# A change to a kernel

A Trainium2 kernel in raw Bass. Each change is traced through the code before it is run; then its result is given, and at the end why.

## The inputs

From the reference program:

~~~python
kernel_name = 'mk_gnn_ffn_d1_gnn_r32_9a3ad0'
~~~

The reference program's inputs, by name, type and shape:

~~~text
x: float32 [10000, 512]
src: int32 [10000]
dst: int32 [10000]
L0_gnn_Ws: float32 [8, 512, 64]
L0_gnn_Wb: float32 [8, 64]
L0_gnn_a_w: float32 [8, 128]
L0_gnn_a_b: float32 [8]
L0_ffn_w_up: float32 [64, 512]
L0_ffn_w_down: float32 [512, 64]
~~~

## The kernel

This version passes the check below. Parts that the changes do not touch are left out, as marked.

~~~python
import itertools
from contextlib import ExitStack
import concourse.bass as bass
from concourse import mybir
ALU = mybir.AluOpType
ACT = mybir.ActivationFunctionType
AX = mybir.AxisListType
F32 = mybir.dt.float32
F32R = mybir.dt.float32r
BF16 = mybir.dt.bfloat16
I32 = mybir.dt.int32
I8 = mybir.dt.int8
ONES8 = 2.36942783e-38
P = 128
# ... lines 15 to 21 left out
def wait(eng, sem, value):
    if isinstance(value, int) and value <= 0:
        return
    eng.wait_ge(sem, value)
class Chain:
    def __init__(self, eng, sem):
        self.eng, self.sem, self.base, self.n = eng, sem, 0, 0
    def mark(self, ins):
        ins.then_inc(self.sem, 1)
        self.n += 1
        return self.base + self.n
    def need(self, mark):
        self.eng.wait_ge(self.sem, mark)
    def link(self, ins):
        self.need(self.mark(ins))
# ... lines 37 to 42 left out
def build(nc, x, src, dst, Ws, Wb, a_w, a_b, w_up, w_down, out):
    N, D = x.shape
    H, _, DH = Ws.shape
    F = w_up.shape[0]
    E = src.shape[0]
    C = D // P
    ET = 80
    EP = E // ET
    GR = 4
    NG = ET // GR
# ... lines 53 to 55 left out
    NT = 80
# ... lines 57 to 59 left out
    SW = H + 2
    NQ = NT // 2
    QS = 4
    YS = 8
    FS = 4
    XO = 7
    XS = 32
    XI = 8
# ... lines 68 to 73 stand in the diff
    rows = nc.dram_tensor("edge_rows", (P * ET, RW), F32, kind="Internal").ap()
    dst_table = nc.dram_tensor("dst_table", (N, H), F32, kind="Internal").ap()
    src_table = nc.dram_tensor("src_table", (N, SW), F32, kind="Internal").ap()
    last_tail = nc.dram_tensor("last_tail", (N - P * (N // P), 1), I32, kind="Internal").ap()
    with ExitStack() as ctx:
        def sb(name, shape, dt=F32):
            return ctx.enter_context(nc.sbuf_tensor(name, shape, dt))
        def sem(name):
            return ctx.enter_context(nc.semaphore(name))
# ... lines 83 to 89 stand in the diff
        identB = sb("identB", [P, P], BF16)
        shift = sb("shift", [P, P])
        before = sb("before", [P, P])
        inv_d = sb("inv_d", [P, P])
# ... lines 94 to 101 left out
        prod = sb("prod", [P, C, H, DH])
        Whi = sb("Whi", [P, C, D], F32R)
# ... lines 104 to 118 left out
        neg_a = sb("neg_a", [P, ET])
        neg_b = sb("neg_b", [P, ET])
# ... lines 121 to 123 left out
        gcol = sb("gcol", [P, ET])
        gates = sb("gates", [P, NG, H, GR + 1])
        headeq = sb("headeq", [P, ET])
        headcnt = sb("headcnt", [P, 1])
        fx = sb("fx", [P, 8])
        fix_idx = sb("fix_idx", [P, 1], I32)
        last_sb = sb("last_sb", [P, NB], I32)
        last_end = sb("last_end", [P, 2], I32)
# ... lines 132 to 148 stand in the diff
        xg_more = sb("xg_more", [P, MORE, D])
        sdst = sb("sdst", [P, TB, GR, H])
        ssrc = sb("ssrc", [P, TB, GR, SW])
        xn = sb("xn", [P, 2, D])
        score = sb("score", [P, 2, H, GR + 1])
        mrun = sb("mrun", [P, 2, H, GR + 1])
        expin = sb("expin", [P, 2, 2, H, GR])
        wc = sb("wc", [P, 2, 2, H, GR + 1])
        den = sb("den", [P, 2, H, GR + 1])
        vbuf = sb("vbuf", [P, 2, D])
        carry = sb("carry", [P, 2, D])
        row = sb("row", [P, 2, GR, RW])
        mB = sb("mB", [P, H, P])
        dB = sb("dB", [P, 2, P])
# ... lines 163 to 175 left out
        asum = sb("asum", [P, 2])
# ... lines 177 to 181 left out
        dn_t = sb("dn_t", [P, C, F], BF16)
        upT = sb("upT", [P, C, F], BF16)
        dnT = sb("dnT", [F, D], BF16)
# ... lines 185 to 248 left out
        stats_done = sem("stats_done")
# ... lines 250 to 255 left out
        x_got2 = [sem(f"x_got2_{i}") for i in range(XS)]
        src_got = [[sem(f"src_got{i}_first"), sem(f"src_got{i}_rest")] for i in range(2)]
        dst_got = [sem(f"dst_got{i}") for i in range(2)]
        normed = sem("normed")
        scored = sem("scored")
        exped = sem("exped")
        t2_done = sem("t2_done")
        hi2_done = sem("hi2_done")
        lo2_done = sem("lo2_done")
        mm_done = sem("mm_done")
        v_done = sem("v_done")
# ... lines 267 to 269 left out
        aux_ready = sem("aux_ready")
        aux_done = sem("aux_done")
        most_done = sem("most_done")
        mB_ready = sem("mB_ready")
        tern_ready = sem("tern_ready")
# ... lines 275 to 291 left out
        h_ready = sem("h_ready")
        ht_ready = sem("ht_ready")
        ht_copied = sem("ht_copied")
        dn_done = sem("dn_done")
# ... lines 296 to 301 stand in the diff
        block = ctx.enter_context(nc.Block())
        DOWN, STD = range(2)
        HLAG, OLAG = 2, 3
        counts = misc_ps[1][:, 256:256 + NB]
        off_ps = misc_ps[1][:, 384:385]
        dn_ps = bank_pair[1:3]
        up_ps, ht_ps = bank[6], bank[7]
        def behind(s, lag, n, i, m):
            return (s - lag) // n if isinstance(s, int) else (YS // n) * i + (m - lag) // n
# ... lines 311 to 324 left out
        def x_sem(t):
            if t < XO:
                return XS - XO + t, 32
            if t < XO + XS:
                return t - XO, 16
            if t < XA:
                return t - XO - XS, 32
            j = (t - XA) % XS
            return j, 16 * (1 + (t - XA) // XS + 1 + (j < XI or j >= XS - XO))
        def flat(ap, i):
            return ap[:, i * D:(i + 1) * D]
        def x_slot(t):
            if t < XO:
                return (vbuf[:, 0, :], carry[:, 0, :], vbuf[:, 1, :], carry[:, 1, :], row[:, 1, 0, 0:D], row[:, 1, 1, 0:D], row[:, 1, 2, 0:D])[t]
            if XO + XS <= t < XA:
                return x_in[:, (t - XO - XS) // 2, (t - XO - XS) % 2, :]
            i = t - XO if t < XO + XS else (t - XA) % XS
            if i == 0:
                return xg_more[:, 0, :]
            if i < 9:
                return xg[:, (i - 1) // GR, (i - 1) % GR, :]
            if i < 14:
                return xg_more[:, i - 8, :]
            if i == 14:
                return qT[:].rearrange("p k d -> p (k d)").bitcast(F32)
            if i == 15:
                return hq[:].rearrange("p a k f -> p (a k f)")
            if i < 18:
                return flat(mB[:].rearrange("p h q -> p (h q)"), i - 16)
            if i < 20:
                return (tailrow, fixrow)[i - 18][:, 0:D]
            if i < 24:
                return prod[:, i - 20, :, :].rearrange("p h d -> p (h d)")
            if i < 28:
                return Wsb[:, i - 24, :, :].rearrange("p h d -> p (h d)")
            if i < 30:
                return flat(awb[:].rearrange("p h d -> p (h d)"), i - 28)
# ... lines 362 to 367 stand in the diff
            return ap.rearrange("p (h d) -> p h d", h=H)
        def over(ap, n):
            return ap.unsqueeze(2).to_broadcast([P, H, n])
        @block.sync
        def _(sp):
            def load(tile, slot, got):
                pair = x_in[:, slot, :, :] if got is x_got1 else y_pair(slot)[:, :, 0:D]
                if isinstance(tile, int) and tile == NT - 2:
# ... lines 376 to 388 left out
            sp.dma_start(src_i[0:EP, :], src.rearrange("(p t) -> p t", t=ET)).then_inc(idx_in, 16)
            sp.dma_start(nxt_i[0:EP - 1, :], dst[1:1 + (EP - 1) * ET].rearrange("(p t) -> p t", t=ET)).then_inc(idx_in, 16)
            sp.dma_start(nxt_i[EP - 1:EP, 0:ET - 1], dst[1 + (EP - 1) * ET:E].rearrange("(p t) -> p t", p=1)).then_inc(idx_in, 16)
            sp.dma_start(prv_i[1:EP, :], dst2[0:EP - 1, ET - 1:ET], allow_slow_non_contiguous=True).then_inc(idx_in, 16)
# ... lines 393 to 418 left out
            sp.wait_ge(normed, XA)
# ... lines 420 to 426 left out
            sp.dma_start(rows_v[:, ET - GR:ET - 2, :], row[:, 1, 0:GR - 2, :]).then_inc(rows_out[1], 16)
            sp.wait_ge(most_done, 2)
            sp.dma_start(rows_v[:, ET - 2, :], row[:, 1, GR - 2, :]).then_inc(rows_out[1], 16)
            sp.wait_ge(group_done, NG)
            sp.dma_start(rows_v[:, ET - 1, :], row[:, 1, GR - 1, :]).then_inc(rows_out[1], 16)
            sp.wait_ge(last_ready, 1)
            sp.dma_start(last_tail.rearrange("n o -> o n"), last_sb[P - 1:P, FULL:NB]).then_inc(tail_put, 16)
            for q in range(3, YS):
                if q == 3:
                    sp.wait_ge(normed, ET)
                if q == 6:
                    sp.wait_ge(rows_out[0], 16 * (NG // 2))
# ... lines 439 to 459 left out
        def _(gp):
# ... lines 461 to 467 left out
            gp.iota(edge_no[:], [[1, ET]], base=0, channel_multiplier=ET).then_inc(consts_set, 1)
# ... lines 469 to 479 left out
            for c in range(C):
                gp.wait_ge(W_in[c], 16)
                gp.tensor_tensor(prod2[:, c, :, :], Wsb[:, c, :, :], awb[:, :, DH:2 * DH], ALU.mult).then_inc(prod2_ready, 1)
            def gather_x(t):
                gp.indirect_dma_start(x_slot(t), None, x, bass.IndirectOffsetOnAxis(ap=gather_i[:, t // GR, 1, t % GR:t % GR + 1], axis=0),
                                      bounds_check=lim_nodes, oob_is_err=False).then_inc(x_got2[x_sem(t)[0]], 16)
            def gather_src(G, b):
                for r in range(GR):
                    gp.indirect_dma_start(ssrc[:, G % TB, r, :], None, src_table, bass.IndirectOffsetOnAxis(ap=gather_i[:, G, 1, r:r + 1], axis=0),
                                          bounds_check=lim_nodes, oob_is_err=False).then_inc(src_got[b][r > 0], 16)
# ... lines 490 to 498 left out
            for c in range(C):
                w = Wsb[:, c, :, :].rearrange("p h d -> p (h d)")
                gp.tensor_tensor(w, w, vbuf[:, 0, :], ALU.add).then_inc(shifted, 1)
            gp.wait_ge(gcol_ready, 1)
            ch.link(gp.memset(gates[:], -BIG))
            gp.tensor_copy(gates[:, :, :, 1:GR + 1],
                           gcol[:].rearrange("p (g s) -> p g s", s=GR).unsqueeze(2).to_broadcast([P, NG, H, GR])).then_inc(gates_ready, 1)
# ... lines 506 to 513 left out
            gp.tensor_tensor(Wlo[:], Wsb[:].rearrange("p c h d -> p c (h d)"), Whi[:].bitcast(F32), ALU.subtract).then_inc(Wlo_ready, 1)
            gp.wait_ge(Wlo_ready, 1)
            gp.wait_ge(shifted, C)
            for n in range(GR + XO):
                gp.wait_ge(lo1_done, 8 + 2 * (len(early) + n))
                if n >= GR:
                    gp.wait_ge(x_got2[x_sem(n - GR)[0]], 16)
                gp.sem_inc(pool_gate, 1)
                gather_x(XO + 24 + n if n < GR else n - GR)
            for j in range(XI):
                gp.wait_ge(lo1_done, NT - XI + j + 1)
                if j % GR == GR - 1:
                    gp.wait_ge(sq1_done, NT - XI + j + 1)
                gp.wait_ge(x_got2[j], 16)
# ... lines 528 to 538 left out
            for G in range(2, NG):
                b = G % 2
                wait(gp, scored, G - TB + 1)
                wait(gp, normed, (G - TB + 1) * GR)
                gp.wait_ge(src_got[b][0], 16 * (G // 2))
                gp.wait_ge(src_got[b][1], 16 * (GR - 1) * (G // 2))
# ... lines 545 to 548 left out
                for t in range(XA + 11 * (G - 2) // 6, XA + 11 * (G - 1) // 6):
                    gp.wait_ge(normed, t - (XS if t >= XA + XS else XA - XO) + 1)
                    gp.wait_ge(x_got2[x_sem(t)[0]], x_sem(t)[1] - 16)
                    gp.sem_inc(pool_gate, 1)
                    gather_x(t)
            gp.wait_ge(normed, XA + 20)
            ch.link(gp.memset(fixrow[:], 0.0))
            gp.wait_ge(rows_out[0], 16 * (NG // 2))
            gp.wait_ge(rows_out[1], 16 * (NG // 2 - 1) + 16 * 3)
# ... lines 558 to 566 left out
            for q in range(NQ):
                a = q % YS
                gp.wait_ge(x_got4[a], 16 * (q // YS) + 16)
                wait(gp, y_ready, q - FS + 1)
# ... lines 571 to 574 left out
                for k in range(2):
                    where = last_sb[:, 2 * q + k:2 * q + k + 1] if q < NQ - 1 else last_end[:, k:k + 1]
                    gp.indirect_dma_start(y_pair(a)[:, k, :], None, rows, bass.IndirectOffsetOnAxis(ap=where, axis=0),
                                          compute_op=ALU.add, bounds_check=lim_rows, oob_is_err=False).then_inc(rg_got[q % FS], 16)
        @block.scalar
        def _(act):
            def high1(t, b, r):
                act.wait_ge(t1_done, t + 1)
                act.activation(xThi[:, b, :, r * P:(r + 1) * P], xt_ps[r].rearrange("p (c n) -> p c n", c=C),
                               ACT.Copy).then_inc(hi1_done, 1)
            def scores1(g, b):
                act.wait_ge(s1_done, g + 1)
                wait(act, back_done, g - 1)
                act.activation(s_sb[:, b, :], sc_ps[b][0:4 * H, :], ACT.Copy).then_inc(s1_copied, 1)
            def group1(g, b):
                more, last = not isinstance(g, int) or g + 1 < NG1, x_in[:, 2 * (1 - b) + 1, 1, :]
                def col(tab):
                    return tab[:, bass.ds(g + 1, 1)]
                if more:
                    for r in range(GR):
                        wait(act, s1_done, g)
                        high1(GR * (g + 1) + r, 1 - b, r)
                        if r == GR - 2:
                            act.activation(junk[:, 0, :], last, ACT.Identity, accum_out=col(xsum)).then_inc(sum1_done, 1)
                    act.wait_ge(sum1_done, g + 2)
                    act.activation(col(xneg), col(xsum), ACT.Copy, scale=-1.0 / D).then_inc(neg1_done, 1)
                if not isinstance(g, int) or g >= 0:
                    scores1(g, b)
                if more:
                    act.wait_ge(neg1_done, g + 2)
                    act.activation(junk[:, 1, :], last, ACT.Square, bias=col(xneg), accum_out=col(xsq)).then_inc(sq1_done, GR)
# ... lines 606 to 608 left out
            for c in range(C):
                group1(2 + c, c % 2)
                act.wait_ge(shifted, c + 1)
                act.activation(Whi[:, c, :], Wsb[:, c, :, :].rearrange("p h d -> p (h d)"), ACT.Copy).then_inc(Whi_ready, 1)
            with act.Fori(1 + C // 2, NG1 // 2 - 1) as i:
                group1(2 * i, 0)
                group1(2 * i + 1, 1)
            group1(NG1 - 2, 0)
            act.wait_ge(var_ready, 1)
            act.activation(stdT[:], varT[:], ACT.Sqrt, bias=epsT[:]).then_inc(std1_ready, 1)
            group1(NG1 - 1, 1)
            act.activation(warm[:, 0:1], epsT[:], ACT.Exp)
# ... lines 621 to 634 stand in the diff
                act.activation(wc[:, G % 2, :, :, 1:GR + 1], expin[:, G % 2, :, :, :], ACT.Exp).then_inc(exped, 1)
            def distances(t):
                if t % GR == 0:
                    wait(act, onehot_ready, t // GR)
                act.activation(apart[:, t % GR, 0:P], iota[:], ACT.Abs, bias=neg_a[:, t:t + 1]).then_inc(apart_done, 1)
                act.activation(apart[:, t % GR, P:P + NB], iota[:, 0:NB], ACT.Abs, bias=neg_b[:, t:t + 1]).then_inc(apart_done, 1)
            def onehots(G):
                act.wait_ge(apart_done, 2 * GR * (G + 1))
                wait(act, onehot_used, G)
                act.activation(onehot[:], apart, ACT.Relu, bias=1.0, scale=-1.0).then_inc(onehot_ready, 1)
# ... lines 645 to 673 stand in the diff
            act.wait_ge(cross_in, 2)
            act.activation(ab[:], ab_in[:], ACT.Exp).then_inc(cross_exp, 1)
            act.activation(warm[:, 1:2], epsT[:], ACT.Sqrt)
            def step(s, m, i=None):
                def on(q):
                    return not isinstance(q, int) or 0 <= q < NQ
                q0, a0, q1, a1, q2 = s, m % YS, s - 1, (m - 1) % YS, s - HLAG
                def square(k):
                    return act.activation(sq_tile(k), y_pair(a0)[:, k, 0:D], ACT.Square, bias=y_pair(a0)[:, k, D:D + 1],
                                          accum_out=sqsum[:, a0, k:k + 1])
                def turned(k):
                    act.wait_ge(qt_ready, 2 * q1 + k + 1)
                    act.activation(qT[:, k, :], bank_pair[0][:, k, :], ACT.Copy, bias=-MAGIC).then_inc(qt_copied[k], 1)
                if on(q1):
                    act.wait_ge(qs_ready, q1 + 1)
                    for k in range(2):
                        act.activation(qm_tile(a1 % 2, k), yc_tile(a1 % 2, k), ACT.Copy, bias=MAGIC,
                                       scale=qsc_up[:, a1 % 2, k:k + 1]).then_inc(qm_ready[k], 1)
# ... lines 692 to 694 left out
                if on(q1):
                    wait(act, up_done, q1)
# ... lines 697 to 701 left out
                if on(q0):
                    act.wait_ge(sq_done, q0 + 1)
                    act.activation(top[:, (a0 + 1) % 2, STD, :], sqsum[:, a0, :], ACT.Sqrt, bias=epsT[:], scale=1.0 / D).then_inc(std_ready, 1)
                if on(q1):
                    act.wait_ge(sup_ready, q1 + 1)
                    wait(act, h_ready, q1)
# ... lines 708 to 719 left out
        def _(pe):
            pe.wait_ge(consts_set, 4)
            def turn1(t, r, slot, loads):
                if r % 2 == 0:
                    pe.wait_ge(x_got1[slot], loads)
                wait(pe, lo1_done, t - GR + 1)
                for c in range(C):
                    mm = pe.transpose(xt_ps[r][:, c * P:(c + 1) * P], x_in[:, slot, r % 2, c * P:(c + 1) * P], identF[:])
                mm.then_inc(t1_done, 1)
            def group1(g, b, loads):
# ... lines 730 to 733 left out
                if back:
                    pe.wait_ge(s1_copied, g)
                    wait(pe, kept, g - 2)
                if not isinstance(g, int) or 0 <= g < NG1:
                    pe.wait_ge(hi1_done, GR * (g + 1))
                    pe.wait_ge(lo1_done, GR * (g + 1))
                    wait(pe, s1_copied, g - 1)
                    for k, part in enumerate((xThi, xTlo)):
                        for c in range(C):
                            mm = pe.matmul(sc_ps[b][0:4 * H, :], wparts[:, c, :], part[:, b, c, :],
                                           start=(k == 0 and c == 0), stop=(k == 1 and c == C - 1))
                    mm.then_inc(s1_done, 1)
                if back:
                    for r in range(GR):
                        mm = pe.matmul(misc_ps[1 - b][:, r * 2 * H:(r + 1) * 2 * H], s_sb[:, 1 - b, r * P:(r + 1) * P],
                                       fold2[:], start=True, stop=True)
                    mm.then_inc(back_done, 1)
            group1(-1, 1, 16)
            pe.wait_ge(idx_ready, 1)
            for c in range(C):
                pe.wait_ge(W_in[c], 16)
                mm = pe.matmul(misc_ps[1], inv_d[:], Wsb[:, c, :, :].rearrange("p h d -> p (h d)"), start=(c == 0), stop=(c == C - 1))
            mm.then_inc(Wmean_ready, 1)
            pe.wait_ge(wsum_ready, 1)
            for c in range(C):
                mm = pe.matmul(misc_ps[0][:, 0:2 * H], inv_d[:], wts[:, c, :], start=(c == 0), stop=(c == C - 1))
            mm.then_inc(wmean_ready, 1)
            pe.wait_ge(wts_ready, 1)
            group1(0, 0, 16)
            group1(1, 1, 32)
            with pe.Fori(1, NG1 // 2 - 1) as i:
                group1(2 * i, 0, 16 * i + 16)
                group1(2 * i + 1, 1, 16 * i + 32)
# ... lines 767 to 778 stand in the diff
                for c in range(C):
                    mm = pe.transpose(xt_ps[r % 2][:, c * P:(c + 1) * P], xn[:, r % 2, c * P:(c + 1) * P], identF[:])
                mm.then_inc(t2_done, 1)
            def count(G, first, final):
                pe.wait_ge(onehot_ready, G + 1)
                for r in range(GR):
                    mm = pe.matmul(counts, onehot[:, r, 0:P], onehot[:, r, P:P + NB],
                                   start=(first and r == 0), stop=(final and r == GR - 1))
# ... lines 787 to 839 stand in the diff
            pe.matmul(xt_ps[0], cmask[:], tailrow[:, 0:D], start=True, stop=True)
            pe.matmul(sc_ps[0][:, 0:H], cmask[:], tailrow[:, D:D + H], start=True, stop=True)
            pe.matmul(sc_ps[0][:, H:2 * H], shift[:], gm[:], start=True, stop=True).then_inc(aux_done, 1)
            pe.wait_ge(fix_ready, 1)
            pe.wait_ge(tern_ready, 2)
            def step(s, m):
                def on(q):
                    return not isinstance(q, int) or 0 <= q < NQ
                q1, b1, q2, b2 = s - 1, (m - 1) % 2, s - HLAG, (m - HLAG) % 2
                if on(q1):
                    for k in range(2):
                        wait(pe, qt_copied[k], q1)
                        pe.wait_ge(qm_ready[k], q1 + 1)
                        for c in range(C):
                            mm = pe.transpose(bank_pair[0][:, k, c * P:(c + 1) * P], qm_tile(b1, k)[:, c * P:(c + 1) * P], identF[:])
                        mm.then_inc(qt_ready, 1)
                if on(q2):
                    pe.wait_ge(h_ready, q2 + 1)
                    wait(pe, ht_copied, q2)
                    for k in range(2):
                        mm = pe.transpose(ht_ps[:, k * P:(k + 1) * P], hq[:, b2, k, :], identF[:])
                    mm.then_inc(ht_ready, 1)
                if on(q1):
                    wait(pe, relu_ready, q1)
                    for k in range(2):
                        pe.wait_ge(qt_copied[k], q1 + 1)
                        for c in range(C):
                            mm = pe.matmul(up_ps[:, k * F:(k + 1) * F], qT[:, k, c * P:(c + 1) * P], upT[:, c, :],
                                           start=(c == 0), stop=(c == C - 1))
                    mm.then_inc(up_done, 1)
                if on(q2):
                    pe.wait_ge(ht_copied, q2 + 1)
                    wait(pe, o_ready, q2 - 1)
                    for k in range(2):
                        mm = pe.matmul(dn_ps[b2][:, k, :], hqT[:, b2, k * P:(k + 1) * P], dnT[:], start=True, stop=True)
                    mm.then_inc(dn_done, 1)
# ... lines 876 to 881 left out
                step(s, s % YS)
        @block.vector
        def _(ve):
# ... lines 885 to 890 stand in the diff
            ve.memset(den[:], 0.0)
            ve.memset(wc[:], 0.0)
            ve.memset(hq[:], 0.0)
            ve.memset(row[:, :, :, D:DEN], 0.0)
            ch.mark(ve.memset(row[:, 1, GR - 1, 0:D], 0.0))
            def tile1(g, t, b, r, slot, loads):
                if r % 2 == 0:
                    ve.wait_ge(x_got1[slot], loads)
                if r < GR - 1:
                    ve.bn_stats(bn_all[:, bass.ds(g, 1), r, :].rearrange("p o s -> p (o s)"), x_in[:, slot, r % 2, :]).then_inc(stats_done, 1)
                ve.wait_ge(hi1_done, t + 1)
                view = (slice(None), b, slice(None), slice(r * P, (r + 1) * P))
                ve.tensor_tensor(xTlo[view], xt_ps[r].rearrange("p (c n) -> p c n", c=C), xThi[view].bitcast(F32),
                                 ALU.subtract).then_inc(lo1_done, 1)
            def keep1(g, b):
                ve.wait_ge(back_done, g + 1)
                ve.tensor_copy(raw_s[:, bass.ds(GR * g, GR), :].rearrange("p t s -> p (t s)"),
                               misc_ps[b][:, 0:GR * 2 * H]).then_inc(kept, 1)
            def group1(g, b, loads):
                for r in range(GR):
                    if not isinstance(g, int) or g + 1 < NG1:
                        wait(ve, s1_done, g)
# ... lines 913 to 925 left out
            ve.tensor_scalar(gcol[:, 1:ET], gcol[:, 1:ET], 1.0, BIG, ALU.subtract, ALU.mult).then_inc(gcol_ready, 1)
# ... lines 927 to 944 left out
            ch.link(ve.tensor_tensor(p0, p0, heads(wbb[:]), ALU.mult))
            ch.link(ve.tensor_reduce(const_s[:], p0, AX.X, ALU.add))
            ch.mark(ve.tensor_tensor(const_s[:], const_s[:], abb[:], ALU.add))
            ve.wait_ge(wmean_ready, 1)
            ch.link(ve.tensor_tensor(wts[:], wts[:], misc_ps[0][:, 0:2 * H].unsqueeze(1).to_broadcast([P, C, 2 * H]),
                                     ALU.subtract))
            ch.link(ve.tensor_copy(wparts[:, :, 0:2 * H], wts[:]))
            ve.tensor_tensor(wparts[:, :, 2 * H:4 * H], wts[:], wparts[:, :, 0:2 * H].bitcast(F32),
                             ALU.subtract).then_inc(wts_ready, 1)
            ve.wait_ge(Wmean_ready, 1)
            ve.scalar_tensor_tensor(vbuf[:, 0, :], wbb[:], 1.0 / D, misc_ps[1], ALU.mult, ALU.subtract).then_inc(shift_ready, 1)
            group1(0, 0, 16)
            group1(1, 1, 32)
# ... lines 958 to 965 stand in the diff
            half_a, half_b = (bn_all[:, :, :, 3 * k + 1] for k in range(2))
# ... lines 967 to 974 stand in the diff
            ch.link(ve.reciprocal(rstdT[:], stdT[:]))
            ch.link(ve.tensor_tensor(stdT[:], rstdT[:], rstdT[:], ALU.mult))
# ... lines 977 to 992 stand in the diff
            ch.link(ve.tensor_scalar(neg_a[:], dst_f[:], 0.5, 1.0 / FULL, ALU.add, ALU.mult))
            ch.link(ve.tensor_scalar(neg_a[:], neg_a[:], 0.5, MAGIC, ALU.subtract, ALU.add))
            ch.link(ve.tensor_scalar(neg_a[:], neg_a[:], MAGIC, float(P - 1), ALU.subtract, ALU.min))
# ... lines 996 to 1001 stand in the diff
            ch.mark(ve.tensor_tensor(fx[:, 1:2], prv_i[:], dst_i[:, 0:1], ALU.is_equal))
            ch.mark(ve.tensor_tensor(fx[:, 2:3], nxt_i[:, ET - 1:ET], dst_i[:, 0:1], ALU.not_equal))
            ch.link(ve.tensor_scalar(fx[:, 3:4], headcnt[:], ET - 0.5, None, ALU.is_lt))
            ch.link(ve.tensor_tensor(fx[:, 4:5], fx[:, 2:3], fx[:, 3:4], ALU.max))
            ch.link(ve.tensor_tensor(fx[:, 5:6], fx[:, 4:5], fx[:, 1:2], ALU.mult))
            ch.link(ve.tensor_scalar(fx[:, 5:6], fx[:, 5:6], 1.0, -float(FAR), ALU.subtract, ALU.mult))
            ch.link(ve.tensor_tensor(fx[:, 6:7], fx[:, 0:1], headcnt[:], ALU.add))
            ch.link(ve.scalar_tensor_tensor(fix_idx[:], fx[:, 6:7], 1.0, fx[:, 5:6], ALU.subtract, ALU.add))
            ch.mark(ve.tensor_copy(dB[:, 0, :], last.to_broadcast([P, P])))
            ch.mark(ve.tensor_copy(dB[:, 1, :], first.to_broadcast([P, P])))
            ve.wait_ge(ffw_in, 32)
# ... lines 1013 to 1028 stand in the diff
                m = mrun[:, b, :, :]
                ve.wait_ge(src_got[b][0], 16 * turn + 16)
                ve.wait_ge(src_got[b][1], 16 * (GR - 1) * turn + 16 * (GR - 1))
                ve.wait_ge(dst_got[b], 16 * GR * turn + 16 * GR)
                ch.mark(ve.tensor_copy(score[:, b, :, 0], mrun[:, 1 - b, :, GR]))
                mark = ch.mark(ve.tensor_tensor(s, sdst[:, q, :, :].rearrange("p s h -> p h s"),
                                                ssrc[:, q, :, 0:H].rearrange("p s h -> p h s"), ALU.add))
# ... lines 1036 to 1048 left out
                ve.tensor_tensor(expin[:, b, 1, :, :], expin[:, b, 1, :, :], m[:, :, 1:GR + 1], ALU.subtract).then_inc(scored, 1)
                yield
            def weights(G, turn, b):
# ... lines 1052 to 1065 left out
                ve.tensor_tensor(both, both, rd[:, b, :, :].unsqueeze(1).to_broadcast([P, 2, H, GR]), ALU.mult).then_inc(w_ready, 1)
                yield
                wait(ve, rows_out[b], 16 * turn)
                ch.mark(ve.tensor_copy(row[:, b, :, RUN:RW].rearrange("p s h -> p h s"), mrun[:, b, :, 1:GR + 1]))
                ch.mark(ve.tensor_copy(row[:, b, :, DEN:RUN].rearrange("p s h -> p h s"), den[:, b, :, 1:GR + 1]))
                yield
            def fold(t, b, r, small, last):
                prev = row[:, b, r - 1, 0:D] if r > 0 else row[:, 1 - b, GR - 1, 0:D]
                if r >= GR - 2 and last:
                    ve.wait_ge(most_done, r - GR + 3)
                elif r > 0:
                    ch.need(fold.mark)
                if isinstance(t, int) and t < 2:
                    ve.wait_ge(normed, 2 * t + 2)
# ... lines 1080 to 1088 stand in the diff
                ve.wait_ge(v_done, t + 1)
                fold.mark = ch.mark(ve.scalar_tensor_tensor(row[:, b, r, 0:D], carry[:, r % 2, :], 1.0, vbuf[:, r % 2, :],
                                                            ALU.mult, ALU.add, accum_out=rowsum[:, b, r:r + 1]))
                def means(lo):
                    ch.need(fold.mark)
                    return ve.tensor_scalar(row[:, b, lo:r + 1, D], rowsum[:, b, lo:r + 1], -1.0 / D, None, ALU.mult)
                if r == GR - 1:
                    means(r if last else 0).then_inc(group_done, 1)
                elif r >= GR - 3 and last:
# ... lines 1098 to 1100 left out
            mlast, dlast = mrun[:, 1, :, GR], den[:, 1, :, GR]
            def early_cross():
                yield
                ve.wait_ge(aux_done, 4)
# ... lines 1105 to 1113 left out
                ve.tensor_tensor(wq_in[:], mlast, gm[:], ALU.subtract).then_inc(cross_in, 1)
                yield
            def early_last():
                ve.wait_ge(counts_done, 1)
                ve.tensor_tensor_scan(counted[:], ones, counts, 0.0, ALU.mult, ALU.add).then_inc(counted_ready, 1)
# ... lines 1119 to 1129 left out
                ve.tensor_scalar(last_sb[:], counted[:], float(FAR), None, ALU.add).then_inc(last_ready, 1)
                yield
            def group(G, turn, b, q, last=False):
                small = itertools.chain(early_last(), early_cross()) if last else scores(G + 1, turn + b, 1 - b, (q + 1) % TB)
                for r in range(GR):
                    if r == 2 and not last:
                        for _ in small:
                            pass
                        small = weights(G + 1, turn + b, 1 - b)
                    if r == 0:
                        ve.wait_ge(w_ready, G + 1)
                        wait(ve, group_done, G)
                    plain = (r == 2 and not last) or (r == 0 and isinstance(G, int) and G == 0)
# ... lines 1143 to 1149 stand in the diff
            ch.mark(ve.tensor_scalar(qsc[:], wsc[:], 1.0 / QMAX, None, ALU.mult))
            ch.link(ve.tensor_scalar(whalf[:, 1, :], wsc[:], -0.5, None, ALU.mult))
            ch.link(ve.tensor_scalar(tern[0:F, :], up_sb[:], whalf[0:F, 1, 0:1], None, ALU.is_lt))
            ch.link(ve.scalar_tensor_tensor(up_t[:], up_sb[:], whalf[0:F, 0, 0:1], tern[0:F, :], ALU.is_gt, ALU.subtract))
            dn2, dt2 = dn_sb[:].rearrange("p c f -> p (c f)"), dn_t[:].rearrange("p c f -> p (c f)")
            ch.link(ve.tensor_scalar(tern[:, 0:C * F], dn2, whalf[:, 1, 1:2], None, ALU.is_lt))
            ch.link(ve.scalar_tensor_tensor(dt2, dn2, whalf[:, 0, 1:2], tern[:, 0:C * F], ALU.is_gt, ALU.subtract))
            ve.sem_inc(aux_ready, 1)
            ve.wait_ge(gates_ready, 1)
            for part in (scores(0, 0, 0, 0), weights(0, 0, 0)):
# ... lines 1160 to 1166 stand in the diff
                ch.enter(i - 1, 20 * TB)
                for k in range(TB):
                    group(TB * i - 2 + k, 2 * i - 1 + k // 2, k % 2, (k + 2) % TB)
            ch.leave(NG // TB - 1)
            group(NG - 2, NG // 2 - 1, 0, 2)
            group(NG - 1, NG // 2 - 1, 1, 3, last=True)
            ve.wait_ge(group_done, NG)
# ... lines 1174 to 1176 left out
            ch.link(ve.tensor_tensor(heads(tailrow[:, 0:D]), heads(row[:, 1, GR - 1, 0:D]), over(tailrow[:, D:D + H], DH), ALU.mult))
            ve.sem_inc(aux_ready, 1)
            ve.wait_ge(aux_done, 5)
# ... lines 1180 to 1183 left out
            ve.tensor_tensor(ab_in[:, 1, :], gmax, mtot[:], ALU.subtract).then_inc(cross_in, 1)
# ... lines 1185 to 1198 left out
            def step(s, m, i=None):
# ... lines 1200 to 1206 left out
                if on(q0):
                    ve.wait_ge(rg_got[a0 % FS], 32 * behind(s, 0, FS, i, m) + 32)
                    wait(ve, qm_ready[1], q0 - 1)
# ... lines 1210 to 1219 left out
                if on(q3):
                    ve.wait_ge(dn_done, q3 + 1)
                    wait(ve, o_out[a3 % 2], 16 * behind(s, OLAG, 2, i, m))
# ... lines 1223 to 1232 left out
                if on(q2):
                    wait(ve, ht_ready, q2 - 1)
                    ch.need(mk["inv"])
                    ve.scalar_tensor_tensor(hq[:, a2 % 2, :, 0:F], hid[:, :, 0:F], QMAX,
                                            v[:, DOWN, :].unsqueeze(2).to_broadcast([P, 2, F]), ALU.mult, ALU.mult).then_inc(h_ready, 1)
# ... lines 1238 to 1244 left out
                if on(q2):
                    ve.wait_ge(ht_ready, q2 + 1)
                    wait(ve, dn_done, q2 - 1)
                    ve.tensor_scalar(hqT[:, m % 2, :], ht_ps[0:F, 0:2 * P], MAGIC, MAGIC, ALU.add, ALU.subtract).then_inc(ht_copied, 1)
# ... lines 1249 to 1256 left out
            ve.wait_ge(normed, ET)
# ... lines 1258 to 1282 left out
~~~

## The check

Each version is built for the chip and then run in the instruction-level simulator with its race detector on. The run must end, and the outputs must be finite and agree with the reference within bounds. A version can fail by a data race, a semaphore race, a deadlock, NaN or inf, wrong values, a read of memory that it has not written, or a refusal by the build. The simulator fills memory that was never written with NaN and refuses most reads of bytes that still belong to an earlier tile. The race detector takes semaphore waits and drains, with what follows from them, as order. Queue order serves between TensorE's matmuls and transposes, except in the row-tile case below; on another engine it does not order a compute instruction's write after an earlier compute instruction's read, whatever the distance. It also counts as data races, when nothing orders them, two engines on one PSUM bank and 32-partition quadrant, reads included; two matmuls from different row tiles of one tiling mode into one bank and quadrant; and two Pool instructions in which different Q7 cores both read or both write the same 16 partitions, the cores being counted from each operand's start partition. A wait on an engine's compute instruction covers its earlier compute instructions. Most reads of SBUF or PSUM bytes last written under another tensor's name are refused, padding included.

## Change 1, to the kernel above

~~~diff
--- before.py
+++ after.py
@@ -68,6 +68,7 @@
     TB = 4
     XA = XO + XS + XI
     MORE = 6
+    OWN = GR
     NB = FULL + TN
     NG1 = NT // GR
     assert EP * ET == E and H * DH == D and C * P == D and FULL == NT - 2
@@ -83,7 +84,7 @@
         bank_pair = [ctx.enter_context(nc.psum_tensor(f"bank_pair{i}", [P, 2, 512], F32)) for i in range(4)]
         bank = [bank_pair[i // 2][:, i % 2, :] for i in range(8)]
         xt_ps = bank[0:4]
-        proj_ps = bank[2:4]
+        proj_ps = bank[2:6]
         sc_ps = bank[4:6]
         misc_ps = bank[6:8]
         identF = sb("identF", [P, P])
@@ -132,17 +133,18 @@
         x_in = sb("x_in", [P, QS, 2, D])
         xThi = sb("xThi", [P, 2, C, GR * P], F32R)
         xTlo = sb("xTlo", [P, 2, C, GR * P], F32R)
-        bn_all = sb("bn_all", [P, NG1, GR - 1, 6])
+        bn_all = sb("bn_all", [P, NG1 + 1, GR - 1, 6])
         xsum = sb("xsum", [P, NG1])
         xneg = sb("xneg", [P, NG1])
         xsq = sb("xsq", [P, NG1])
         junk = sb("junk", [P, 2, D])
         raw_s = sb("raw_s", [P, NT, 2 * H])
-        meanT = sb("meanT", [P, NT])
-        varT = sb("varT", [P, NT])
-        difT = sb("difT", [P, NT])
-        stdT = sb("stdT", [P, NT])
-        rstdT = sb("rstdT", [P, NT])
+        meanT = sb("meanT", [P, NT + OWN])
+        varT = sb("varT", [P, NT + OWN])
+        difT = sb("difT", [P, NT + OWN])
+        stdT = sb("stdT", [P, NT + OWN])
+        rstdT = sb("rstdT", [P, NT + OWN])
+        own_b = sb("own_b", [P, OWN])
         dst_tab = sb("dst_tab", [P, NT, H])
         src_tab = sb("src_tab", [P, NT, SW])
         xg = sb("xg", [P, 2, GR, D])
@@ -296,6 +298,7 @@
         o_ready = sem("o_ready")
         o_out = [sem(f"o_out{i}") for i in range(2)]
         tail_out = sem("tail_out")
+        own_ready = sem("own_ready")
         x_main = x[0:FULL * P, :].rearrange("(p j) d -> p j d", j=FULL)
         out_main = out[0:FULL * P, :].rearrange("(p j) d -> p j d", j=FULL)
         rows_v = rows[0:P * ET, :].rearrange("(p t) w -> p t w", t=ET)
@@ -362,6 +365,10 @@
             return (wbb[:], zrow[:, 0:D])[i - 30]
         def qm_tile(b, k):
             return (vbuf, carry)[b][:, k, :]
+        def ring_view(r):
+            return slice(None), r % 2, slice(None), slice(r // 2 * P, (r // 2 + 1) * P)
+        def bank_of(t, r):
+            return proj_ps[r - 2 if isinstance(t, int) and t >= ET - 2 else r]
         def sq_tile(k):
             return xn[:, k, :]
         def heads(ap):
@@ -621,14 +628,18 @@
             def norm_tile(t):
                 G, r = t // GR, t % GR
                 act.wait_ge(x_got2[x_sem(t)[0]], x_sem(t)[1])
-                act.wait_ge(src_got[G % 2][r > 0], 16 * ((GR - 1) ** (r > 0)) * (G // 2 + 1))
                 wait(act, t2_done, t - 1)
-                act.activation(xn[:, r % 2, :], x_slot(t), ACT.Identity, bias=ssrc[:, G % TB, r, H:H + 1],
-                               scale=ssrc[:, G % TB, r, H + 1:H + 2]).then_inc(normed, 1)
+                if t < OWN - 1:
+                    act.wait_ge(own_ready, 1)
+                    by, to = own_b[:, t:t + 1], rstdT[:, NT + t:NT + t + 1]
+                else:
+                    act.wait_ge(src_got[G % 2][r > 0], 16 * ((GR - 1) ** (r > 0)) * (G // 2 + 1))
+                    by, to = ssrc[:, G % TB, r, H:H + 1], ssrc[:, G % TB, r, H + 1:H + 2]
+                act.activation(xn[:, r % 2, :], x_slot(t), ACT.Identity, bias=by, scale=to).then_inc(normed, 1)
             def high2(t):
                 act.wait_ge(t2_done, t + 1)
-                wait(act, mm_done, t - 1)
-                act.activation(xThi[:, t % 2, :, 0:P], xt_ps[t % 2].rearrange("p (c n) -> p c n", c=C),
+                wait(act, mm_done, t - 3)
+                act.activation(xThi[ring_view(t % GR)], xt_ps[t % 2].rearrange("p (c n) -> p c n", c=C),
                                ACT.Copy).then_inc(hi2_done, 1)
             def exps(G):
                 act.wait_ge(scored, G + 1)
@@ -645,29 +656,40 @@
             def ternary_out():
                 act.wait_ge(aux_done, 3)
                 act.activation(upT[:].rearrange("p c f -> p (c f)"), misc_ps[0].bitcast(BF16)[:, 0:C * F], ACT.Copy).then_inc(tern_ready, 1)
-                act.activation(dnT[:], misc_ps[1].bitcast(BF16)[0:F, 0:D], ACT.Copy).then_inc(tern_ready, 1)
+                act.activation(dnT[:], misc_ps[0].bitcast(BF16)[0:F, D:2 * D], ACT.Copy).then_inc(tern_ready, 1)
+            norm_tile(0)
+            norm_tile(1)
+            high2(0)
+            norm_tile(2)
+            high2(1)
             act.wait_ge(ab_ready, 1)
             for t in range(GR):
                 distances(t)
             onehots(0)
-            norm_tile(0)
-            for G in range(NG):
-                if G == NG - 1:
-                    act.wait_ge(scored, NG)
-                    act.activation(mB[:], over(mrun[:, 1, :, GR], P), ACT.Copy).then_inc(mB_ready, 1)
+            high2(2)
+            norm_tile(3)
+            high2(3)
+            exps(0)
+            norm_tile(4)
+            for t in range(GR):
+                distances(t + GR)
+            onehots(1)
+            for G in range(1, NG):
                 for r in range(GR):
                     t = G * GR + r
                     high2(t)
+                    if r == 1:
+                        exps(G)
                     if t + 1 < ET:
                         norm_tile(t + 1)
-                    if t == 0:
-                        exps(0)
-                    if t == 2:
+                    if t == 6:
                         ternary_out()
+                    if t == GR * (NG - 1) + 1:
+                        act.wait_ge(scored, NG)
+                        act.activation(mB[:], over(mrun[:, 1, :, GR], P), ACT.Copy).then_inc(mB_ready, 1)
                     if G < NG - 1:
                         distances(t + GR)
                 if G < NG - 1:
-                    exps(G + 1)
                     onehots(G + 1)
             act.wait_ge(cross_in, 1)
             act.activation(wq[:], wq_in[:], ACT.Exp).then_inc(cross_exp, 1)
@@ -767,12 +789,13 @@
             group1(NG1 - 2, 0, 16 * (NG1 // 2))
             group1(NG1 - 1, 1, None)
             group1(NG1, 0, None)
-            pe.wait_ge(aux_ready, 1)
-            for k in range(2):
-                mm = pe.matmul(misc_ps[0][:, k * P:(k + 1) * P], dB[:, k, :], identF[:], start=True, stop=True)
-            mm.then_inc(aux_done, 1)
-            pe.matmul(misc_ps[1][:, 0:1], inv_d[0:F, :], asum[0:F, 0:1], start=True, stop=True)
-            pe.matmul(misc_ps[1][:, 1:2], inv_d[:], asum[:, 1:2], start=True, stop=True).then_inc(aux_done, 1)
+            def aux():
+                pe.wait_ge(aux_ready, 1)
+                for k in range(2):
+                    mm = pe.matmul(misc_ps[0][:, k * P:(k + 1) * P], dB[:, k, :], identF[:], start=True, stop=True)
+                mm.then_inc(aux_done, 1)
+                pe.matmul(misc_ps[1][:, 0:1], inv_d[0:F, :], asum[0:F, 0:1], start=True, stop=True)
+                pe.matmul(misc_ps[1][:, 1:2], inv_d[:], asum[:, 1:2], start=True, stop=True).then_inc(aux_done, 1)
             def turn2(t, r):
                 pe.wait_ge(normed, t + 1)
                 wait(pe, lo2_done, t - 1)
@@ -787,53 +810,59 @@
                 mm.then_inc(counts_done if final else onehot_used, 1)
             def project(t, r):
                 pe.wait_ge(hi2_done, t + 1)
-                wait(pe, v_done, t - 1)
-                ps = proj_ps[r % 2]
+                wait(pe, v_done, t - 1 if isinstance(t, int) and t >= ET - 2 else t - 3)
+                ps = bank_of(t, r)
+                _, half, _, cols = ring_view(r)
                 for c in range(C):
-                    hi = xThi[:, r % 2, c, 0:P]
+                    hi = xThi[:, half, c, cols]
                     pe.matmul(ps[:], hi, Whi[:, c, :], start=(c == 0), stop=False)
                     pe.matmul(ps[:], hi, Wlo[:, c, :], start=False, stop=False)
                 pe.wait_ge(lo2_done, t + 1)
                 for c in range(C):
-                    mm = pe.matmul(ps[:], xTlo[:, r % 2, c, 0:P], Whi[:, c, :], start=False, stop=(c == C - 1))
+                    mm = pe.matmul(ps[:], xTlo[:, half, c, cols], Whi[:, c, :], start=False, stop=(c == C - 1))
                 mm.then_inc(mm_done, 1)
             def ternary():
                 pe.wait_ge(aux_ready, 2)
                 for c in range(C):
                     pe.transpose(misc_ps[0].bitcast(BF16)[:, c * F:(c + 1) * F], up_t[:, c * P:(c + 1) * P], identB[0:F, 0:F])
                 for c in range(C):
-                    mm = pe.transpose(misc_ps[1].bitcast(BF16)[0:F, c * P:(c + 1) * P], dn_t[:, c, :], identB[:])
+                    mm = pe.transpose(misc_ps[0].bitcast(BF16)[0:F, D + c * P:D + (c + 1) * P], dn_t[:, c, :], identB[:])
                 mm.then_inc(aux_done, 1)
             pe.wait_ge(Wlo_ready, 1)
             turn2(0, 0)
-            for t in range(GR):
-                turn2(t + 1, (t + 1) % GR)
-                project(t, t)
-                if t == 1:
-                    ternary()
-                if t == 3:
-                    pe.wait_ge(tern_ready, 2)
-                    count(0, True, False)
+            turn2(1, 1)
+            project(0, 0)
+            turn2(2, 2)
+            project(1, 1)
+            aux()
+            project(2, 2)
+            turn2(3, 3)
+            ternary()
+            count(0, True, False)
+            turn2(4, 0)
+            turn2(5, 1)
+            project(3, 3)
             with pe.Fori(1, NG - 1) as i:
                 for r in range(GR):
                     t = GR * i + r
-                    turn2(t + 1, (r + 1) % GR)
+                    turn2(t + 2, (r + 2) % GR)
                     project(t, r)
                     if r == 0:
                         count(i, False, False)
             def early_cross():
                 pe.wait_ge(mB_ready, 1)
+                pe.wait_ge(v_done, ET - GR)
                 for h in range(H):
                     mm = pe.transpose(sc_ps[h // 4][:, (h % 4) * P:(h % 4 + 1) * P], mB[:, h, :], identF[:])
                 mm.then_inc(aux_done, 1)
             for t in range(GR * (NG - 1), ET):
-                if t + 1 < ET:
-                    turn2(t + 1, (t + 1) % GR)
+                if t + 2 < ET:
+                    turn2(t + 2, (t + 2) % GR)
                 project(t, t % GR)
                 if t == GR * (NG - 1):
                     count(NG - 1, False, True)
+                if t == GR * (NG - 1) + 1:
                     early_cross()
-                if t == GR * (NG - 1) + 1:
                     pe.wait_ge(counted_ready, 1)
                     pe.matmul(off_ps, before[:], counted[:, NB - 1:NB], start=True, stop=True).then_inc(off_done, 1)
             pe.wait_ge(aux_ready, 3)
@@ -885,6 +914,8 @@
             ch = Chain(ve, dve_chain)
             ve.memset(inv_d[:], 1.0 / D)
             ve.memset(epsT[:], LN_EPS)
+            ve.memset(meanT[:], 0.0)
+            ve.memset(varT[:], 1.0)
             ve.memset(magicN[:], -MAGIC)
             ve.memset(mrun[:], 0.0)
             ve.memset(top[:], 1.0)
@@ -958,8 +989,11 @@
             with ve.Fori(1, NG1 // 2 - 1) as i:
                 group1(2 * i, 0, 16 * i + 16)
                 group1(2 * i + 1, 1, 16 * i + 32)
+            for t in range(OWN - 1):
+                ve.wait_ge(x_got2[x_sem(t)[0]], x_sem(t)[1])
+                ve.bn_stats(bn_all[:, NG1, t, :], x_slot(t)).then_inc(stats_done, 1)
             group1(NG1 - 2, 0, 16 * (NG1 // 2))
-            ve.wait_ge(stats_done, (GR - 1) * NG1)
+            ve.wait_ge(stats_done, (GR - 1) * (NG1 + 1))
             ve.wait_ge(sq1_done, NT)
             by_dve = (slice(None), slice(None), slice(0, GR - 1))
             m_all, v_all, d_all = (tab[:].rearrange("p (g r) -> p g r", r=GR) for tab in (meanT, varT, difT))
@@ -967,8 +1001,8 @@
             ch.mark(ve.tensor_tensor(m_all[by_dve], half_a, half_b, ALU.add))
             ch.mark(ve.tensor_tensor(d_all[by_dve], half_a, half_b, ALU.subtract))
             ch.link(ve.tensor_tensor(v_all[by_dve], bn_all[:, :, :, 2], bn_all[:, :, :, 5], ALU.add))
-            ch.mark(ve.tensor_scalar(m_all[:, :, GR - 1], xsum[:], 2.0 / D, None, ALU.mult))
-            ch.mark(ve.tensor_scalar(v_all[:, :, GR - 1], xsq[:], 1.0 / D, None, ALU.mult))
+            ch.mark(ve.tensor_scalar(m_all[:, 0:NG1, GR - 1], xsum[:], 2.0 / D, None, ALU.mult))
+            ch.mark(ve.tensor_scalar(v_all[:, 0:NG1, GR - 1], xsq[:], 1.0 / D, None, ALU.mult))
             ch.link(ve.scalar_tensor_tensor(d_all[by_dve], d_all[by_dve], 0.25, d_all[by_dve], ALU.mult, ALU.mult))
             ve.scalar_tensor_tensor(v_all[by_dve], v_all[by_dve], 1.0 / D, d_all[by_dve], ALU.mult, ALU.add).then_inc(var_ready, 1)
             ve.wait_ge(std1_ready, 1)
@@ -977,16 +1011,25 @@
             ch.link(ve.scalar_tensor_tensor(stdT[:], varT[:], LN_EPS, stdT[:], ALU.add, ALU.mult))
             ch.link(ve.tensor_scalar(stdT[:], stdT[:], -0.5, 1.5, ALU.mult, ALU.add))
             ch.link(ve.tensor_tensor(rstdT[:], rstdT[:], stdT[:], ALU.mult))
+            ch.link(ve.scalar_tensor_tensor(own_b[:], meanT[:, NT:NT + OWN], -0.5, rstdT[:, NT:NT + OWN], ALU.mult, ALU.mult))
+            ve.tensor_scalar(own_b[:], own_b[:], 1.0, None, ALU.add).then_inc(own_ready, 1)
             group1(NG1 - 1, 1, None)
             group1(NG1, 0, None)
             ve.wait_ge(kept, NG1)
-            rb = rstdT[:].unsqueeze(2).to_broadcast([P, NT, H])
-            ch.link(ve.scalar_tensor_tensor(src_tab[:, :, H], meanT[:], -0.5, rstdT[:], ALU.mult, ALU.mult))
+            rb = rstdT[:, 0:NT].unsqueeze(2).to_broadcast([P, NT, H])
+            ch.link(ve.scalar_tensor_tensor(src_tab[:, :, H], meanT[:, 0:NT], -0.5, rstdT[:, 0:NT], ALU.mult, ALU.mult))
             ch.mark(ve.tensor_scalar(src_tab[:, :, H], src_tab[:, :, H], 1.0, None, ALU.add))
-            ch.mark(ve.tensor_copy(src_tab[:, :, H + 1], rstdT[:]))
+            ch.mark(ve.tensor_copy(src_tab[:, :, H + 1], rstdT[:, 0:NT]))
             ve.tensor_tensor(src_tab[:, :, 0:H], raw_s[:, :, H:2 * H], rb, ALU.mult).then_inc(tables_ready, 1)
             ch.link(ve.tensor_tensor(dst_tab[:], raw_s[:, :, 0:H], rb, ALU.mult))
             ve.tensor_tensor(dst_tab[:], dst_tab[:], const_s[:].unsqueeze(1).to_broadcast([P, NT, H]), ALU.add).then_inc(tables_ready, 1)
+            def low2(t, r):
+                ve.wait_ge(hi2_done, t + 1)
+                wait(ve, mm_done, t - 3)
+                view = ring_view(r)
+                ve.tensor_tensor(xTlo[view], xt_ps[r % 2].rearrange("p (c n) -> p c n", c=C), xThi[view].bitcast(F32),
+                                 ALU.subtract).then_inc(lo2_done, 1)
+            low2(0, 0)
             ve.wait_ge(iota_ready, 1)
             ch.mark(ve.tensor_copy(iota[:], iota_i))
             ch.mark(ve.memset(ones, 1.0))
@@ -996,6 +1039,7 @@
             ch.link(ve.scalar_tensor_tensor(neg_b[:], neg_a[:], float(FULL), dst_f[:], ALU.mult, ALU.subtract))
             ch.link(ve.tensor_scalar(neg_a[:], neg_a[:], -1.0, None, ALU.mult))
             ve.sem_inc(ab_ready, 1)
+            low2(1, 1)
             first, last = dst_f[:, 0:1], dst_f[:, ET - 1:ET]
             ch.link(ve.tensor_scalar(headeq[:], dst_f[:], first, 0.0, ALU.is_equal, ALU.add, accum_out=headcnt[:]))
             ch.mark(ve.tensor_copy(fx[:, 0:1], edge_no[:, 0:1]))
@@ -1013,16 +1057,11 @@
             ch.mark(ve.tensor_reduce(asum[0:F, 0:1], up_sb[:], AX.X, ALU.add, apply_absolute_value=True))
             ch.link(ve.tensor_reduce(asum[:, 1:2], dn_sb[:].rearrange("p c f -> p (c f)"), AX.X, ALU.add, apply_absolute_value=True))
             ve.sem_inc(aux_ready, 1)
+            low2(2, 2)
             ve.wait_ge(aux_done, 1)
             ch.link(ve.tensor_scalar(egate[:], misc_ps[0][:, 0:P], last, 1.0, ALU.is_equal, ALU.subtract))
             ch.mark(ve.tensor_scalar(egate[:], egate[:], BIG, None, ALU.mult))
             ch.mark(ve.scalar_tensor_tensor(cmask[:], misc_ps[0][:, P:2 * P], last, before[:], ALU.is_equal, ALU.mult))
-            def low2(t, r):
-                ve.wait_ge(hi2_done, t + 1)
-                wait(ve, mm_done, t - 1)
-                view = (slice(None), r % 2, slice(None), slice(0, P))
-                ve.tensor_tensor(xTlo[view], xt_ps[r % 2].rearrange("p (c n) -> p c n", c=C), xThi[view].bitcast(F32),
-                                 ALU.subtract).then_inc(lo2_done, 1)
             def scores(G, turn, b, q):
                 gate = gates[:, bass.ds(G, 1), :, :].rearrange("p o h s -> p (o h) s")
                 s = score[:, b, :, 1:GR + 1]
@@ -1080,9 +1119,9 @@
                 ch.mark(ve.tensor_tensor(heads(carry[:, r % 2, :]), heads(prev), over(wc[:, b, 1, :, r + 1], DH), ALU.mult))
                 next(small, None)
                 ve.wait_ge(mm_done, t + 1)
-                ve.tensor_tensor(heads(vbuf[:, r % 2, :]), heads(proj_ps[r % 2]), over(wc[:, b, 0, :, r + 1], DH), ALU.mult).then_inc(v_done, 1)
-                if not last or r < GR - 2:
-                    low2(t + 2, r)
+                ve.tensor_tensor(heads(vbuf[:, r % 2, :]), heads(bank_of(t, r)), over(wc[:, b, 0, :, r + 1], DH), ALU.mult).then_inc(v_done, 1)
+                if not last or r < GR - 3:
+                    low2(t + 3, (r + 3) % GR)
                 else:
                     next(small, None)
                 next(small, None)
@@ -1143,7 +1182,6 @@
                     fold(G * GR + r, b, r, iter(()) if plain else small, last)
                 for _ in small:
                     pass
-            low2(0, 0)
             ve.wait_ge(aux_done, 2)
             ch.link(ve.tensor_scalar(wsc[:], misc_ps[1][:, 0:2], 1.0 / F, Q_EPS, ALU.mult, ALU.max))
             ch.mark(ve.tensor_scalar(whalf[:, 0, :], wsc[:], 0.5, None, ALU.mult))
@@ -1160,7 +1198,6 @@
                 for _ in part:
                     pass
             ch.need(ch.base + ch.n)
-            low2(1, 1)
             group(0, 0, 0, 0)
             group(1, 0, 1, 1)
             with ve.Fori(1, NG // TB) as i:
~~~

### Trace

**Step 1. Hunks in order.**
- `OWN = GR` is 4. `proj_ps` grows to banks 2–5, overlapping `sc_ps` (4, 5).
- `bn_all` gains a group. `meanT`, `varT`, `difT`, `stdT`, `rstdT` gain 4 columns. `own_b` and `own_ready` are new.
- `ring_view` gives four positions in `xThi`/`xTlo`. `bank_of` sends tiles 78 and 79 to banks 2 and 3.
- ACT: tiles 0–2 take bias and scale from `own_b`/`rstdT`; `high2` waits `mm_done` at t-3. `dnT` comes from `misc_ps[0]`. The opening order changes, and the `exps` and `mB` positions move.
- PE: `aux()` moves behind `project(1)`, `turn2` runs two ahead, `project` waits `v_done` t-3, dn transposes move to bank 6, and `early_cross` moves to t=77 with a `v_done` wait.
- DVE: two memsets, three `bn_stats` on gathered rows, the `own_b` chain, `low2(0..2)` among the setup, and `low2(t + 3, ...)` in `fold`.

**Step 2. Are the gathered rows there when `bn_stats` reads them, without a cycle?** Tiles 0–2 sit in `vbuf[:,0]`, `carry[:,0]`, `vbuf[:,1]`. `x_sem(t)` gives semaphore 25+t at 32. Gather n=t+4 waits `lo1_done` at 8+2(len(early)+n), and `x_got2` at 16 from tile 32+t. The definition of `early` is left out. However, n=10 in passing code needs at most 80, so len(early) ≤ 26, and tile 2 (n=6) needs at most 72. After the DVE loop, `group1(17)` has done `tile1` for group 18, so `lo1_done` is 76. No cycle. The old `norm_tile` read the same bytes on all 128 partitions, so they are written there.

**Step 3. Statistics.** `stats_done` receives 3×20+3=63, matching `(GR - 1) * (NG1 + 1)`. The padding column 83 is covered by `ve.memset(meanT[:], 0.0)` and `ve.memset(varT[:], 1.0)`, so Sqrt over all 84 columns reads written data. `difT`'s fourth column is never read, because `d_all` goes through `by_dve`. `own_b` is -0.5·meanT·rstd+1, the same formula as `src_tab[:, :, H]`. `rstdT` is linked before it, and `own_ready` is carried by the last write.

**Step 4. Do later writes to `vbuf`/`carry` race with the `bn_stats` reads?** The `stats_done` wait at 63 covers them on DVE. The ACT reads remain covered by `normed, 2 * t + 2` in folds 0 and 1.

**Step 5. Opening trips.**
- ACT: norm 0, norm 1, high 0, norm 2 (`t2_done` ≥ 1), high 1, then `ab_ready`.
- DVE `low2(0)` needs only hi2=1. `ab_ready` follows, then `low2(1)`, `aux_ready`=1 and `low2(2)`.
- PE: turn 0, turn 1, project 0 (lo2=1), turn 2 (lo2≥1), project 1 (lo2=2), `aux()`, project 2. ACT `high2(2)` follows `onehots(0)` and needs t2=3, already issued. `low2(2)` follows.
- PE turn 3 needs norm 3, which uses `src_got[0][1]` ≥ 48 after `high2(2)`. `ternary()` needs `aux_ready`=2, which DVE gives after `aux_done`=2. `count(0)` needs `onehot_ready`=1.
- ACT `exps(0)` needs `scored`=1 from DVE, which needs no later PE work. Norm 4 lets turn 4 run.
- Turn 5 needs lo2≥4, from `low2(3)` in fold 0: mm_done=1 and `w_ready` are reachable. It also needs norm 5, after `onehots(1)`, whose `onehot_used`=1 came from `count(0)`.
The start completes.

**Step 6. Middle trip: can `exps(G)` at r=1 block what DVE needs?** `scored` G+1 comes at the latest at r=2 of group G-1, in fold 4G-3 after its `low2(4G)` or, for G=1, just after that fold. That fold needs project 4G-3, and its `low2(4G)` needs `high2(4G)`. Both precede. `high2(4G+1)` needs turn 4G+1, which PE issues before project 4G-1 and which needs lo2≥4G, from fold 4G-4. For G=1, turn 6 waits norm 6, then `scored`=2, then fold 1 with mm_done=2, already reached. Fold 3's `low2(6)` then follows turn 6. No cycle.

**Step 7. Ring reuse.** Tiles t and t+4 share a quarter. `high2(t)` and `low2(t)` both wait `mm_done` ≥ t-3, so tile t-4's matmuls are complete. The phase 1 reads of these buffers precede `t2_done` on PE, and `low2` inherits that through `hi2_done`.

**Step 8. PSUM banks 2–5.** Project 2 first writes bank 4; `group1(NG1, ...)` has waited `s1_copied` ≥ 20, so ACT has left `sc_ps`. In the loop, `v_done` ≥ t-3 frees the bank of tile t-4. At the end, tile 78 reuses bank 2 of tile 76 and waits 77; tile 79 reuses bank 3 of tile 77 and waits 78. DVE calls the same `bank_of` with integer t in the last group, so reader and writer agree.

**Step 9. Can `early_cross` hit a bank still being read?** Banks 4 and 5 last held tiles 74 and 75. `pe.wait_ge(v_done, ET - GR)` is 76, covering both. Projects 78 and 79 stay off banks 4 and 5, so DVE's reading there meets no projection write.

**Step 10. Bank 6 and bank 7.** Ternary writes bank 6 after `aux_ready`=2, which DVE raises after reading the `dB` products. Up occupies bf16 columns 0:C*F, at most D since F≤128; dn begins at D. `count(0)` starts bank 7 after that same wait, so DVE's read of `misc_ps[1][:, 0:2]` is over. The Trainium skill says `first_mm` clears a whole bank's bits on the 32-partition quadrants its output touches, here all of them; nothing else starts in bank 7 until `off_ps`, after `counted_ready`. The removed `tern_ready` wait thus protects nothing still needed there, and a later `pe.wait_ge(tern_ready, 2)` remains before `step`.

**Step 11. Last trips.** Turns run 0–5, 6–77 in the loop, then 78 and 79. `low2` runs 0–2, then folds 0–76 give 3–79. In fold 76, `early_last` may wait for PE: count 19 needs project 76 (lo2=77), and `off_done` needs project 77 (lo2=78), `mB_ready` and `v_done`=76. All are available after fold 75. `mB_ready` follows norm 78 and `scored`=20. No deadlock.

**Step 12. Other edges.** `mB` as x slots 16/17 last served tile 64, long finished by ACT's `t2_done` waits. `ssrc` reuse still waits `normed` and `scored`. SBUF growth is a few hundred bytes; the total cannot be formed. What `iota_i`, `ones` and `apart` are views of is left out, so an overlap with the newly used columns of `xThi`/`xTlo` cannot be checked.

**Step 13. Weighing.** No printed line shows a fault. The riskiest access is the projection into banks shared with `sc_ps`; `pe.wait_ge(v_done, ET - GR)` and `bank_of` close it. The forecast is a pass, with residual doubt about the unseen views.

Verdict before the run: it passes the check (chance of passing: 82 in 100).

### Result

The version passed the check. It also gave the right result on a Trainium2 chip.

## Why change 1 passed

A near version deadlocked:

~~~text
DeadlockException: Deadlock detected!
simulate(): machine quiescent with 6 timeline(s) still parked — deadlock:
  Core 0: ACT waits for PE, PE waits for ACT.
  The program has branches, so an instruction said to be still to come may never run.
  Core 0: ACT is stuck at I-1621 (Activation, kernel.py:655): onehot_used (Sem121) is 0 and must be >= 1. PE I-3180 (Matmult, kernel.py:808) would add 1, but comes 20 instructions after I-3157, where PE is stuck; 1 more instruction would add to it.
[cut]
~~~

From that version to this one:

~~~diff
--- before.py
+++ after.py
@@ -839,8 +839,8 @@
             turn2(3, 3)
             ternary()
+            count(0, True, False)
             turn2(4, 0)
             turn2(5, 1)
             project(3, 3)
-            count(0, True, False)
             with pe.Fori(1, NG - 1) as i:
                 for r in range(GR):
~~~

The place that could most easily have broken is the opening order of ACT and PE. `onehots(1)` contains `wait(act, onehot_used, G)` before its activation, so ACT needs `onehot_used` at 1, and only `count(0, True, False)` on PE gives that first increment. ACT issues `norm_tile(5)` only after `onehots(1)`, and `turn2(5, 1)` waits `pe.wait_ge(normed, t + 1)`, that is 6. So `count(0, ...)` must stand before `turn2(5, 1)` on PE's queue. Here it stands directly after `ternary()`, where its own wait, `onehot_ready` at 1, is met by the earlier `onehots(0)`.

The near version put it after `project(3, 3)`. Its message shows ACT parked on `onehot_used` at 0, with the PE increment 20 instructions beyond the one where PE is stuck. The part of the message shown does not name PE's semaphore, but it says that PE waits for ACT. With ACT parked in `onehots(1)`, the wait for `normed` in `turn2(5, 1)` is the only PE wait on ACT up to that `count` that is left unmet, so I-3157 belongs there. Each engine then waits for work behind the other's stalled instruction.

The kernel before the change also had `count(0, ...)` after `project(3, 3)`. It was safe there because turns ran one ahead: tile 5 was first turned inside `pe.Fori`. The deciding rule comes from the code: each queue issues in order, and these waits close a cycle.

The trace in hindsight. The forecast was right. Step 5 decided it: it traced that turn 5 needs "norm 5, after `onehots(1)`, whose `onehot_used`=1 came from `count(0)`", the very edge the near version broke.

Step 13 named the projection banks shared with `sc_ps` as riskiest, while the near run shows a neighbouring order that deadlocks in the opening. The pass settles, for the simulator, step 12's doubt over the views of `iota_i`, `ones` and `apart`, whose lines are left out, and the SBUF total. Step 2 rested partly on the unprinted `early`, bounded from the passing kernel. The correct chip result is a separate observation.

To carry over. When a software pipeline is made to run one tile further ahead, recheck each prologue step that releases another engine: it must stand on its queue before the first wait whose producer comes after that release.
